# A change to a kernel

A Trainium2 kernel in raw Bass. Each change is traced through the code before it is run; then its result is given, and at the end why.

## The inputs

The reference program's inputs, by name, type and shape:

~~~text
x: float32 [4, 1024, 1024]
ctx_1024: float32 [4, 1024, 512]
L0_xattn_Wq: float32 [128, 512]
L0_xattn_bq: float32 [128]
L0_xattn_Wk: float32 [128, 512]
L0_xattn_bk: float32 [128]
L0_ffn_gate_w: float32 [8, 1024]
L0_ffn_w1: float32 [8, 704, 1024]
L0_ffn_w2: float32 [8, 1024, 704]
L0_ffn_w3: float32 [8, 704, 1024]
L0_ffn_sw1: float32 [704, 1024]
L0_ffn_sw2: float32 [1024, 704]
L0_ffn_sw3: float32 [704, 1024]
L0_ffn_expert_bias: float32 [8]
~~~

## The kernel

This version passes the check below. Parts that the changes do not touch are left out, as marked.

~~~python
from contextlib import ExitStack
import numpy as np
import concourse.bass as bass
import concourse.mybir as mybir
from concourse.alu_op_type import AluOpType as ALU
F32 = mybir.dt.float32
F32R = mybir.dt.float32r
BF16 = mybir.dt.bfloat16
I32 = mybir.dt.int32
U32 = mybir.dt.uint32
ACT = mybir.ActivationFunctionType
AX = mybir.AxisListType.X
P = 128
B, L, D = 4, 1024, 1024
TOK = B * L
NT = TOK // P
# ... lines 17 to 20 left out
E, HID = 8, 704
REST = HID - 512
PARTS = (slice(512, HID), slice(0, 512))
HC = -(-HID // P)
HTAIL = HID - (HC - 1) * P
TOPK = 2
REG = TOK + P
ET = TOPK * TOK // P + E - 1
# ... lines 29 to 38 left out
BLK = 512
NB = TOK // BLK
JT = BLK // P
NCH = 2 * HID // P
ITEMS = HC
AHEAD = 8
EBUF = 3
def nth(n, ring):
    return 16 * (n // ring + 1)
class Sems:
    def __init__(self, ctx, nc):
        def one(name):
            return ctx.enter_context(nc.semaphore(name))
        def ring(name, n):
            return [one(f"{name}{i}") for i in range(n)]
        self.c_pool, self.c_gate = one("c_pool"), one("c_gate")
        self.d_w, self.d_bias, self.d_gate, self.d_idle = ring("d_w", 2), one("d_bias"), one("d_gate"), one("d_idle")
        self.a_w, self.v_w = one("a_w"), one("v_w")
        self.d_c = [ring(f"d_c{p}_", 2) for p in (0, 1)]
        self.a_ch, self.v_cl = one("a_ch"), one("v_cl")
        self.p_u, self.a_uh, self.v_ul = one("p_u"), one("a_uh"), one("v_ul")
        self.d_spill = ring("d_spill", 3)
        self.d_k, self.d_q = ring("d_k", 2), ring("d_q", 4)
        self.p_en, self.v_max, self.a_exp, self.v_inv, self.a_att = (
            one(n) for n in ("p_en", "v_max", "a_exp", "v_inv", "a_att"))
        self.p_att, self.a_atth, self.v_attl = one("p_att"), one("a_atth"), one("v_attl")
        self.d_xt, self.a_xh, self.v_xl = ring("d_xt", 2), one("a_xh"), one("v_xl")
        self.d_x, self.v_bn, self.v_mv, self.g_ve, self.g_r, self.v_nm, self.a_xp = (
            ring("d_x", 3), one("v_bn"), one("v_mv"), one("g_ve"), one("g_r"), one("v_nm"), one("a_xp"))
        self.p_mm, self.v_x1, self.d_x1 = one("p_mm"), one("v_x1"), ring("d_x1", 3)
        self.v_bn2, self.v_mv2, self.g_ve2, self.g_r2, self.v_x2 = (
            one(n) for n in ("v_bn2", "v_mv2", "g_ve2", "g_r2", "v_x2"))
        self.p_x2t, self.a_x2t, self.d_x2t = one("p_x2t"), one("a_x2t"), ring("d_x2t", 2)
        self.d_s1, self.a_s1, self.v_s1 = ring("d_s1_", 2), one("a_s1"), one("v_s1")
        self.d_s2, self.a_s2, self.v_s2 = ring("d_s2_", 3), one("a_s2"), one("v_s2")
        self.p_up, self.a_sh, self.v_hs, self.d_h = one("p_up"), one("a_sh"), one("v_hs"), ring("d_h", 3)
        self.p_gate, self.a_lg, self.p_lg, self.v_lg, self.a_sig = (
            one(n) for n in ("p_gate", "a_lg", "p_lg", "v_lg", "a_sig"))
        self.v_rt, self.v_routed, self.p_rk, self.v_de, self.v_dest = (
            one(n) for n in ("v_rt", "v_routed", "p_rk", "v_de", "v_dest"))
        self.d_xo, self.v_xo, self.a_dsp, self.d_dsp = ring("d_xo", 2), one("v_xo"), one("a_dsp"), ring("d_dsp", 2 * TOPK)
        self.p_cnt, self.v_plan, self.d_tail, self.v_slot = one("p_cnt"), one("v_plan"), one("d_tail"), one("v_slot")
        self.d_wup, self.d_wdn, self.g_w = ring("d_wup", EBUF), ring("d_wdn", EBUF), one("g_w")
        self.d_g = ring("d_g", GR)
        self.p_ru, self.a_sil, self.v_rh = one("p_ru"), one("a_sil"), one("v_rh")
# ... lines 84 to 91 stand in the diff
    def __init__(self, nc, ctx):
        place = -(-nc.sbuf_base // 32) * 32
        def at(name, shape, dt, offset):
            return nc.alloc_sbuf_tensor_at(name, shape, dt, offset=offset)
        def size(shape, dt):
            return -(-int(np.prod(shape[1:])) * (2 if dt == BF16 else 4) // 32) * 32
        def region(name, start, room):
            used = start
            def take(n, shape, dt):
                nonlocal used
                t = at(f"{name}_{n}", shape, dt, used)
                used += size(shape, dt)
                assert used <= start + room, (name, n, used - start, room)
                return t
            return take
        keep = region("keep", place, KEEP)
        self.ident_f, self.ident_b = keep("ident_f", [P, P], F32), keep("ident_b", [P, P], BF16)
        self.ones_b, self.before = keep("ones_b", [P, P], BF16), keep("before", [P, P], BF16)
        self.zeros = keep("zeros", [P, D], BF16)
        self.g1, self.g2 = keep("g1", [P, DC, 2 * E], F32R), keep("g2", [P, DC, 2 * E], F32R)
        self.sel16, self.eb = keep("sel16", [2 * E, E], F32), keep("eb", [P, E], F32)
        self.index8, self.region = keep("index8", [P, E], F32), keep("region", [P, E], F32)
        self.eps, self.half_neg = keep("eps", [P, 1], F32), keep("half_neg", [P, 1], F32)
        self.bias = keep("bias", [P, 2], F32)
        self.dest_all, self.slot_all = keep("dest_all", [P, TOPK, NT], F32), keep("slot_all", [P, TOPK, NT], I32)
        self.mv1, self.mv2 = keep("mv1", [P, NT, 2], F32), keep("mv2", [P, NT, 2], F32)
        self.rstd1, self.rstd2, self.nm1 = (keep(n, [P, NT], F32) for n in ("rstd1", "rstd2", "nm1"))
# ... lines 119 to 123 left out
        self.table = keep("table", [1, 2, ET], I32)
        self.ends, self.order = keep("ends", [1, E], I32), keep("order", [1, E], I32)
# ... lines 126 to 133 left out
        pro = region("pro", a1, 65536)
# ... lines 135 to 140 left out
        rows = region("rows", w, 45056)
        self.xh, self.xl = ([rows(f"x{n}{p}", [P, DC, P], F32R) for p in (0, 1)] for n in "hl")
# ... lines 143 to 148 left out
        keys = region("keys", q, 28672)
# ... lines 150 to 152 left out
        spare = region("spare", s, room)
# ... lines 154 to 156 left out
        self.xt = [at("xt0", [P, 2, DC, BLK], F32R, q), at("xt1", [P, 2, DC, BLK], F32R, a1 + 24576)]
        last = region("last", a1 + 57344, 8192)
        self.st2 = [last(f"st2_{p}", [P, BLK], F32) for p in range(3)]
        self.lgt = last("lgt", [2 * E, BLK], F32)
        more = region("more", s + 4096, room - 4096)
        self.st1 = [more(f"st1_{p}", [P, BLK], F32) for p in range(2)]
        more = region("scores", w + 38912, 1024)
# ... lines 164 to 168 left out
        hid = region("hid", w, 24576)
        self.sh = [hid(f"sh{p}", [P, BLK], F32) for p in (0, 1)]
        self.hs = [hid(f"hs{p}", [P, BLK], F32) for p in range(3)]
# ... lines 172 to 181 left out
        pln = region("pln", a1 + 57344, 8192)
        self.past, self.inside = pln("past", [1, ET, E + 1], F32), pln("inside", [1, ET, E + 1], F32)
        self.index, self.row, self.turn, self.over = (pln(n, [1, ET], F32) for n in ("index", "row", "turn", "over"))
        pls = region("pls", a1 + 57344 + 7168, 1024)
        self.cnt_i, self.rows_i = pls("cnt_i", [P, E], I32), pls("rows_i", [P, 2, E], I32)
        self.tiles, self.key = pls("tiles", [P, E], F32), pls("key", [P, E], F32)
        self.base, self.first, self.until, self.move, self.rank9 = (
            pls(n, [P, E + 1], F32) for n in ("base", "first", "until", "move", "rank9"))
        self.moved, self.step = pls("moved", [P, E], F32), pls("step", [P, E], F32)
        pairs = region("pairs", s + 4096, 512)
        self.larger, self.part8 = pairs("larger", [P, E, E], F32), pairs("part8", [P, E, E], F32)
        slt = region("slt", w, 4096)
        self.part = slt("part", [P, TOPK * NT], F32)
        self.slot = [slt(f"slot{p}", [P, TOPK * NT], F32) for p in (0, 1)]
        up, down = DC * 2 * HID, HC * D
        apart = (q - a0) // 2
        every = at("we", [P, 2 * (apart // 2) + up + down + 16], BF16, a0)
        bufs = [every[:, k * (apart // 2):k * (apart // 2) + up + down] for k in range(EBUF)]
        self.w_up = [t[:, 0:up].rearrange("p (c n) -> p c n", n=2 * HID) for t in bufs]
        self.w_down = [t[:, up:up + down].rearrange("p (c n) -> p c n", n=D) for t in bufs]
        self.we = every
        self.apart = apart // 2
        rt = region("rt", w + 24576, 20480)
        self.gt = [rt(f"gt{p}", [P, DC, P], BF16) for p in range(GR)]
        self.rh = [rt(f"rh{p}", [P, HC * P], BF16) for p in (0, 1)]
        self.ht = [rt(f"ht{p}", [P, HC, P], BF16) for p in (0, 1)]
        rl = region("rl", a1 + 57344, 7168)
        self.y = [rl(f"y{p}", [P, D], BF16) for p in (0, 1)]
        self.sil = rl("sil", [P, HID], F32)
        wds = region("wds", a0 + 2 * (up + down), 53248)
# ... lines 212 to 224 stand in the diff
    def dram(name, shape, dt):
        return nc.dram_tensor(name, shape, dt, kind="Internal").ap()
    xt_d = dram("xt_d", [NB, P, DC, BLK], F32)
    x1_d = dram("x1_d", [NT, P, D], F32)
    rows_d = dram("rows_d", [GROWS, D], BF16)
    y_d = dram("y_d", [ET * P, D], BF16)
    qk_d = dram("qk_d", [NU, P, 2, GROUP], F32)
    h_d = dram("h_d", [NB, P, HC, BLK], F32)
    with ExitStack() as ctx:
        s = Sems(ctx, nc)
        m = Mem(nc, ctx)
        spilled = [u for u in range(NU) if (u % 2 == 0 and u >= 8) or (u % 2 == 1 and u >= 4)]
        spill_at = {u: n for n, u in enumerate(spilled)}
        def unit_to(u):
            g, i = u // 2, u % 2
            if u in spill_at:
                return [m.res[spill_at[u] % 3][:, hl] for hl in (0, 1)]
            half = slice((g % 2) * GROUP, (g % 2 + 1) * GROUP)
            return [(m.q0 if i else m.kbuf[g // 2])[:, hl, half] for hl in (0, 1)]
        def query(u):
            if u < BT:
                return [m.q0[:, hl, u * P:(u + 1) * P] for hl in (0, 1)]
            return [m.qring[u % 4][:, hl] for hl in (0, 1)]
        units_of = {0: (4, 5), 1: (6, 7), 2: (8,), 3: (9, 10), 4: (11,), 5: (12, 13), 6: (14,), 7: (15,), 8: ()}
        split_in = {0: (3,), 1: (4,), 2: (5,), 4: (6,), 5: (7,)}
        def energies(u):
            return m.pb if u < AHEAD and u % 2 else m.pc
        def wu_piece(k, h):
            cs = slice(4 * h, 4 * h + 4)
            return (sw13[k][:, cs, :], m.wu[k][:, 0, cs, :].rearrange("p c n -> p (c n)"),
                    m.wu[k][:, 1, cs, :].rearrange("p c n -> p (c n)"))
        def xt_piece(b, c):
            return xt_d[b][:, c, :], m.xt[b % 2][:, 0, c, :], m.xt[b % 2][:, 1, c, :]
        early = [(k, h) for k in (0, 1) for h in (0, 1)] + [(-1, c) for c in range(DC)] + \
                [(k, h) for k in range(2, 8) for h in (0, 1)]
        PAIR0 = len(early)
        def early_piece(n):
            k, h = early[n]
            return xt_piece(0, h) if k < 0 else wu_piece(k, h)
        late = []
        late_in = {}
        for b in range(NB - 1):
            for p in range(5 if b == 0 else 3):
                first = len(late)
                if p < 3:
                    late += [(b + 1, c) for c in ((0, 1, 2), (3, 4, 5), (6, 7))[p]]
                if b == 0 and p >= 2:
                    late += [(-1 - (6 + p), 0), (-1 - (6 + p), 1)]
                late_in[b, p] = range(first, len(late))
        def late_piece(n):
            k, h = late[n]
            return wu_piece(-1 - k, h) if k < 0 else xt_piece(k, h)
        dispatched = {(b, p): () for b in range(NB) for p in range(ITEMS)}
        for b in range(NB):
# ... lines 279 to 284 stand in the diff
        def sync_program(eng):
            eng.dma_start(m.raww[:, 0], wqk[:, 0]).then_inc(s.d_w[0], 16)
            for h in (0, 1):
                eng.dma_start(m.cf[0][:, 2 * h:2 * h + 2], ctxt[0][:, 2 * h:2 * h + 2]).then_inc(s.d_c[0][h], 16)
            eng.dma_start(m.bias[:], bqk).then_inc(s.d_bias, 16)
            eng.dma_start(m.raww[:, 1], wqk[:, 1]).then_inc(s.d_w[1], 16)
            for h in (0, 1):
                eng.dma_start(m.cf[1][:, 2 * h:2 * h + 2], ctxt[1][:, 2 * h:2 * h + 2]).then_inc(s.d_c[1][h], 16)
            eng.dma_start(m.graw[:], gate_w).then_inc(s.d_gate, 16)
            eng.dma_start(m.eb[:], ebias.broadcast_to([P, E])).then_inc(s.d_gate, 16)
            def load_xt(t):
                if t >= 2:
                    eng.wait_ge(s.a_xh, t - 1)
                    eng.wait_ge(s.v_xl, t - 1)
                eng.dma_start(m.xraw[t % 2][:], xt[t]).then_inc(s.d_xt[t % 2], 16)
            def load_x(t):
                if t >= 3:
                    eng.wait_ge(s.v_x2, t - 2)
                    eng.wait_ge(s.d_x1[t % 3], nth(t - 3, 3))
                eng.dma_start(m.xr[t % 3][:], x[t]).then_inc(s.d_x[t % 3], 16)
            def load_q(u):
                unit = 2 * (u // 4) + 1
                n = spill_at[unit]
                eng.wait_ge(s.d_spill[n % 3], nth(n, 3))
                if u >= 12:
                    eng.wait_ge(s.p_en, u - 3)
                eng.dma_start(m.qring[u % 4][:].bitcast(F32), qk_d[unit][:, :, (u % 4) * P:(u % 4 + 1) * P]).then_inc(
                    s.d_q[u % 4], 16)
            def load_k(b):
                eng.wait_ge(s.p_en, BT * (b - 1))
                for half in (0, 1):
                    unit = 4 * b + 2 * half
                    n = spill_at[unit]
                    eng.wait_ge(s.d_spill[n % 3], nth(n, 3))
# ... lines 319 to 339 left out
            def load_early(n):
# ... lines 341 to 343 left out
                if early[n] == (-1, 0):
                    for t in range(JT):
                        eng.wait_ge(s.d_x2t[t % 2], nth(t, 2))
# ... lines 347 to 374 left out
            def load_late(n):
# ... lines 376 to 378 left out
                if late[n][0] > 0 and late[n][1] == 0:
                    b = late[n][0]
                    for t in range(JT * b, JT * b + JT):
                        eng.wait_ge(s.d_x2t[t % 2], nth(t, 2))
                eng.dma_start(m.st2[n % 3][:].rearrange("p (c n) -> p c n", n=P) if late[n][0] < 0
                              else m.st2[n % 3][:], late_piece(n)[0]).then_inc(s.d_s2[n % 3], 16)
            def load_xo(t):
# ... lines 386 to 389 left out
                eng.wait_ge(s.d_x1[t % 3], nth(t, 3))
                eng.dma_start(m.xo[t % 2][:], x1_d[t]).then_inc(s.d_xo[t % 2], 16)
            def store_h(n):
                b, p = n // ITEMS, n % ITEMS
                eng.wait_ge(s.v_hs, n + 1)
                if p < ITEMS - 1:
                    eng.dma_start(h_d[b][:, p, :], m.hs[n % 3][:]).then_inc(s.d_h[n % 3], 16)
                else:
                    for half in (0, 1):
                        eng.dma_start(h_d[b][half * HTAIL:(half + 1) * HTAIL, p, :],
                                      m.hs[n % 3][P - HTAIL:P, :]).then_inc(s.d_h[n % 3], 16)
            def load_g(t):
                if t >= GR:
                    eng.wait_ge(s.p_ru, t - GR + 1)
                row = eng.value_load(m.table[0:1, 0, t:t + 1], min_val=0, max_val=GROWS - P)
                eng.dma_start(m.gt[t % GR][:], rows_d[bass.ds(row, P), :], transpose=True).then_inc(s.d_g[t % GR], 16)
            def first_rows():
                eng.wait_ge(s.v_plan, PLAN)
                for k in range(2 * TOPK):
                    eng.wait_ge(s.d_dsp[k], 16 * NT // 2)
                eng.wait_ge(s.d_tail, 16 * E)
                eng.wait_ge(s.d_idle, 16 * IDLE)
                for t in range(GD):
                    load_g(t)
            eng.wait_ge(s.p_mm, NT)
            for n in late_in[0, 0]:
                load_late(n)
            store_x2t(NT - 1)
            for b in range(NB):
                for p in range(ITEMS):
                    n = b * ITEMS + p
                    if (b, p) in late_in and (b, p) != (0, 0):
                        for k in late_in[b, p]:
                            load_late(k)
                    for t in dispatched[b, p]:
                        load_xo(t)
                    if b == NB - 1 and p == 0:
                        eng.wait_ge(s.v_plan, PLAN_ROWS)
                        for e in range(E):
                            row = eng.value_load(m.rows_i[0:1, 1, e:e + 1], min_val=e * REG, max_val=e * REG + TOK)
                            eng.dma_start(rows_d[bass.ds(row, P), :], m.zeros[:]).then_inc(s.d_tail, 16)
# ... lines 431 to 450 stand in the diff
                if t == 40:
                    eng.wait_ge(s.v_wd, HC + 1)
# ... lines 453 to 460 stand in the diff
                eng.dma_start(m.xd[t % 4][:], x1_d[t]).then_inc(s.d_xd[t % 4], 16)
            def store_o(t):
# ... lines 463 to 473 stand in the diff
            for t in range(NT - 4, NT):
                eng.wait_ge(s.d_o[t % 4], nth(t, 4))
        CONSTS = 12
        PLAN_ROWS = 2
        PLAN = 37
        SLOTS = 4 + 2 * E + 1
        def gpsimd_program(eng):
            eng.memset(m.ident_f[:], 0.0).then_inc(s.c_pool, 1)
            eng.memset(m.ones_b[:], 1.0).then_inc(s.c_pool, 1)
            eng.memset(m.zeros[:], 0.0).then_inc(s.c_pool, 1)
            eng.wait_ge(s.c_pool, 3)
            eng.affine_select(out=m.ident_f[:], in_=m.ident_f[:], compare_op=ALU.not_equal, fill=1.0, base=0,
                              pattern=[[-1, P]], channel_multiplier=1).then_inc(s.c_pool, 1)
            eng.affine_select(out=m.before[:], in_=m.ones_b[:], compare_op=ALU.is_gt, fill=0.0, base=0,
                              pattern=[[1, P]], channel_multiplier=-1).then_inc(s.c_pool, 1)
            eng.iota(m.index8[:], pattern=[[1, E]], base=0, channel_multiplier=0,
                     allow_small_or_imprecise_dtypes=True).then_inc(s.c_pool, 1)
            eng.iota(m.region[:], pattern=[[REG, E]], base=0, channel_multiplier=0,
                     allow_small_or_imprecise_dtypes=True).then_inc(s.c_pool, 1)
            eng.memset(m.half_neg[:], -0.5).then_inc(s.c_pool, 1)
            eng.memset(m.eps[:], EPS).then_inc(s.c_pool, 1)
            eng.wait_ge(s.c_pool, 9)
            eng.tensor_copy(m.ident_b[:], m.ident_f[:]).then_inc(s.c_pool, 1)
            eng.tensor_copy(m.sel16[:], m.ident_f[0:2 * E, 0:E]).then_inc(s.c_pool, 1)
            eng.wait_ge(s.c_pool, 11)
            eng.tensor_tensor(m.sel16[:], m.sel16[:], m.ident_f[0:2 * E, E:2 * E], ALU.add).then_inc(s.c_pool, 1)
            def rstd_rows(t):
# ... lines 501 to 520 left out
            def load_up(k, e):
                buf = (k + 2) % EBUF
                for cs in (slice(0, DC // 2), slice(DC // 2, DC)):
                    eng.dma_start(m.w_up[buf][:, cs, :],
                                  w13[bass.ds(e, 1)][:, :, cs, :].rearrange("o p c n -> p (o c) n")).then_inc(
                                      s.d_wup[buf], 16)
            def load_down(k, e):
                buf = (k + 2) % EBUF
                eng.dma_start(m.w_down[buf], w2[bass.ds(e, 1)].rearrange("o p c n -> p (o c) n")).then_inc(
                    s.d_wdn[buf], 16)
            def expert_of(k):
                return eng.value_load(m.order[0:1, k:k + 1], min_val=0, max_val=E - 1)
            for t in range(NT):
                b, j = t // JT, t % JT
                if t == (NB - 1) * JT:
                    eng.wait_ge(s.p_lg, NB)
                    eng.iota(m.index[:], pattern=[[1, ET]], base=0, channel_multiplier=0,
                             allow_small_or_imprecise_dtypes=True).then_inc(s.c_pool, 1)
                    eng.iota(m.base[:], pattern=[[REG, E + 1]], base=0, channel_multiplier=0,
                             allow_small_or_imprecise_dtypes=True).then_inc(s.c_pool, 1)
                eng.wait_ge(s.a_dsp, t + 1)
                eng.wait_ge(s.v_dest, b + 1)
                for k in range(TOPK):
                    eng.indirect_dma_start(
                        rows_d, bass.IndirectOffsetOnAxis(ap=m.dest[b % 2][:, k, j:j + 1], axis=0),
                        m.dsp[t % 2 * TOPK + k][:], None).then_inc(s.d_dsp[t % 2 * TOPK + k], 16)
            def loaded(k):
                eng.wait_ge(s.d_wup[(k + 2) % EBUF], 32 * (k // EBUF + 1))
                eng.sem_inc(s.g_w, 1)
                eng.wait_ge(s.d_wdn[(k + 2) % EBUF], 16 * (k // EBUF + 1))
                eng.sem_inc(s.g_w, 1)
            for p in (0, 1):
                eng.memset(m.rh[p][:, HID:HC * P], 0.0).then_inc(s.c_pad, 1)
            for t in range(GD):
# ... lines 555 to 583 stand in the diff
            eng.wait_ge(s.v_slot, SLOTS)
            for t in range(NT):
                if t >= 3:
                    eng.wait_ge(s.v_s, 2 * (t - 2))
                for k in range(TOPK):
                    eng.indirect_dma_start(
                        m.yd[t % 3][:, k], None, y_d,
                        bass.IndirectOffsetOnAxis(ap=m.slot_all[:, k, t:t + 1], axis=0)).then_inc(s.d_yd[t % 3], 16)
        def scalar_program(eng):
            def split_ctx(g):
                for h in (0, 1):
                    eng.wait_ge(s.d_c[g % 2][h], nth(g, 2))
                    if g >= 2:
                        eng.wait_ge(s.p_u, 2 * g - 2)
                    eng.copy(m.ch[g % 2][:, 2 * h:2 * h + 2], m.cf[g % 2][:, 2 * h:2 * h + 2]).then_inc(s.a_ch, 1)
            def unit_high(u):
                if u in spill_at and spill_at[u] >= 3:
                    n = spill_at[u]
                    eng.wait_ge(s.d_spill[n % 3], nth(n - 3, 3))
                eng.wait_ge(s.p_u, u + 1)
                eng.activation(unit_to(u)[0], m.pa[:, u % 2], ACT.Identity,
                               bias=m.bias[:, u % 2:u % 2 + 1]).then_inc(s.a_uh, 1)
            def exponent(u):
                eng.wait_ge(s.v_max, u + 1)
                if u >= 2:
                    eng.wait_ge(s.p_att, u - 1)
                    eng.wait_ge(s.v_inv, u - 1)
                eng.activation(m.expd[u % 2][:], energies(u)[:].rearrange("p h n -> p (h n)"), ACT.Exp,
# ... lines 612 to 616 left out
            def att_high(u):
                b = u // BT
                eng.wait_ge(s.p_att, u + 1)
                if b == 1:
                    eng.wait_ge(s.p_u, NU)
                    eng.wait_ge(s.v_ul, NU)
                    for n in range(len(spilled) - 3, len(spilled)):
                        eng.wait_ge(s.d_spill[n % 3], nth(n, 3))
                if b >= 2:
                    eng.wait_ge(s.p_mm, BT * (b - 1))
                eng.copy(m.att[b % 2][:, 0, :, (u % BT) * P:(u % BT + 1) * P],
                         m.pd[:].rearrange("p h (c n) -> p (h c) n", n=P)).then_inc(s.a_atth, 1)
            def x_high(t):
                eng.wait_ge(s.d_xt[t % 2], nth(t, 2))
                if t >= 2:
                    eng.wait_ge(s.p_mm, t - 1)
                eng.copy(m.xh[t % 2][:], m.xraw[t % 2][:]).then_inc(s.a_xh, 1)
# ... lines 634 to 637 left out
            def x2t_copy(t):
                eng.wait_ge(s.p_x2t, t + 1)
                if t == 0:
                    for n in range(len(spilled) - 3, len(spilled)):
                        eng.wait_ge(s.d_spill[n % 3], nth(n, 3))
                else:
                    eng.wait_ge(s.d_x2t[(t - 1) % 2], nth(t - 1, 2))
                eng.copy(m.x2t[:], m.pd[:].rearrange("p h (c n) -> p (h c) n", n=P)).then_inc(s.a_x2t, 1)
            def early_high(n):
# ... lines 647 to 651 left out
                eng.wait_ge(s.d_s1[n % 2], nth(n, 2))
                eng.copy(early_piece(n)[1], m.st1[n % 2][:]).then_inc(s.a_s1, 1)
            for i in (0, 1):
                eng.wait_ge(s.d_w[i], 16)
                eng.copy(m.w_h[:, i], m.raww[:, i]).then_inc(s.a_w, 1)
# ... lines 657 to 680 left out
            eng.copy(m.g2[:], m.graw[:]).then_inc(s.c_gate, 1)
# ... lines 682 to 698 left out
            def late_high(n):
                if late[n][0] > 1 and late[n][1] == 0:
                    eng.wait_ge(s.p_up, ITEMS * (late[n][0] - 1))
                eng.wait_ge(s.d_s2[n % 3], nth(n, 3))
                eng.copy(late_piece(n)[1], m.st2[n % 3][:]).then_inc(s.a_s2, 1)
            def silu(n):
                bank = (m.pa, m.pb)[n % 2]
                eng.wait_ge(s.p_up, n + 1)
                if n >= 2:
                    eng.wait_ge(s.v_hs, n - 1)
                if n % ITEMS < ITEMS - 1:
                    eng.activation(m.sh[n % 2][:], bank[:, 0], ACT.Silu).then_inc(s.a_sh, 1)
                else:
                    eng.activation(m.sh[n % 2][P - HTAIL:P], bank[0:HTAIL, 0], ACT.Silu).then_inc(s.a_sh, 1)
            def logits_out(b):
# ... lines 714 to 716 left out
                eng.copy(m.lgt[:], m.pc[0:2 * E, 0]).then_inc(s.a_lg, 1)
# ... lines 718 to 720 left out
            def rows_out(t):
# ... lines 722 to 724 left out
                if t >= 2:
                    for k in range(TOPK):
                        eng.wait_ge(s.d_dsp[to + k], nth(t - 2, 2))
                elif t == 1:
                    eng.wait_ge(s.a_x2t, NT)
                    eng.wait_ge(s.d_x2t[(NT - 1) % 2], nth(NT - 1, 2))
                eng.activation(m.dsp[to][:], m.xo[t % 2][:], ACT.Copy, scale=m.wsc[b % 2][:, 0, j:j + 1])
                eng.activation(m.dsp[to + 1][:], m.xo[t % 2][:], ACT.Copy,
                               scale=m.wsc[b % 2][:, 1, j:j + 1]).then_inc(s.a_dsp, 1)
            logits_out(0)
            for b in range(NB):
                for p in range(ITEMS):
                    for k in late_in.get((b, p), ()):
                        late_high(k)
                    silu(ITEMS * b + p)
                    if b == 0 and p == 0:
                        exp_neg(0)
                    if p == 2 and b + 1 < NB:
                        logits_out(b + 1)
                    if p == 3 and b + 1 < NB:
                        exp_neg(b + 1)
                    for t in dispatched[b, p]:
                        rows_out(t)
            def routed_silu(t):
                eng.wait_ge(s.p_ru, t + 1)
                gates = (m.pc[:, 1, 0:REST], m.pc[:, 0])
                for i, cols in enumerate(PARTS):
                    if t >= 1:
                        eng.wait_ge(s.v_rh, 2 * (t - 1) + i + 1)
                    eng.activation(m.sil[:, cols], gates[i], ACT.Silu).then_inc(s.a_sil, 1)
            def y_left(t):
                eng.wait_ge(s.p_dn, t + 1)
# ... lines 757 to 780 stand in the diff
            def split_ctx(g):
                for h in (0, 1):
                    eng.wait_ge(s.a_ch, 2 * g + h + 1)
                    eng.tensor_tensor(m.cl[g % 2][:, 2 * h:2 * h + 2], m.cf[g % 2][:, 2 * h:2 * h + 2],
                                      m.ch[g % 2][:, 2 * h:2 * h + 2].bitcast(F32), ALU.subtract).then_inc(s.v_cl, 1)
            def unit_low(u):
                high, low = unit_to(u)
                eng.wait_ge(s.a_uh, u + 1)
                eng.scalar_tensor_tensor(low, m.pa[:, u % 2], m.bias[:, u % 2:u % 2 + 1], high.bitcast(F32),
                                         ALU.add, ALU.subtract).then_inc(s.v_ul, 1)
            def maximum(u):
                eng.wait_ge(s.p_en, u + 1)
                if u >= 2:
                    eng.wait_ge(s.a_exp, u - 1)
                eng.tensor_reduce(m.nmax[u % 2][:], energies(u)[:].rearrange("p h n -> p (h n)"), AX, ALU.max,
                                  negate=True).then_inc(s.v_max, 1)
            def inverse(u):
                eng.wait_ge(s.a_exp, u + 1)
                if u >= 2:
                    eng.wait_ge(s.a_att, u - 1)
                eng.reciprocal(m.rinv[u % 2][:], m.rsum[u % 2][:]).then_inc(s.v_inv, 1)
            def att_low(u):
                b = u // BT
                cols = slice((u % BT) * P, (u % BT + 1) * P)
                eng.wait_ge(s.a_atth, u + 1)
                eng.tensor_tensor(m.att[b % 2][:, 1, :, cols], m.pd[:].rearrange("p h (c n) -> p (h c) n", n=P),
                                  m.att[b % 2][:, 0, :, cols].bitcast(F32), ALU.subtract).then_inc(s.v_attl, 1)
# ... lines 808 to 811 left out
            def row_stats(t):
                eng.wait_ge(s.d_x[t % 3], nth(t, 3))
# ... lines 814 to 836 left out
            def normal(t):
# ... lines 838 to 840 left out
                else:
                    for n in range(len(spilled) - 3, len(spilled)):
                        eng.wait_ge(s.d_spill[n % 3], nth(n, 3))
# ... lines 844 to 914 left out
            def product(n):
                bank = (m.pa, m.pb)[n % 2]
                eng.wait_ge(s.a_sh, n + 1)
                if n >= 3:
                    eng.wait_ge(s.d_h[n % 3], stored(n - 3))
                if n % ITEMS < ITEMS - 1:
                    eng.tensor_tensor(m.hs[n % 3][:], m.sh[n % 2][:], bank[:, 1], ALU.mult).then_inc(s.v_hs, 1)
                else:
                    eng.tensor_tensor(m.hs[n % 3][P - HTAIL:P], m.sh[n % 2][P - HTAIL:P], bank[P - HTAIL:P, 0],
# ... lines 924 to 976 left out
            def destinations(b):
                eng.wait_ge(s.p_rk, b + 1)
                stride(eng.tensor_tensor(
                    m.rank[:], m.pc[:, 1, JT * E:2 * JT * E].rearrange("p (j e) -> p j e", e=E),
                    m.region[:].unsqueeze(1).broadcast_to([P, JT, E]), ALU.add))
# ... lines 982 to 988 left out
            def row_normal(t):
                eng.wait_ge(s.d_xo[t % 2], nth(t, 2))
                eng.tensor_scalar(m.xo[t % 2][:], m.xo[t % 2][:], m.mv2[:, t, 0:1], m.rstd2[:, t:t + 1],
                                  ALU.subtract, ALU.mult).then_inc(s.v_xo, 1)
            def plan():
# ... lines 994 to 1016 left out
                mark(eng.tensor_scalar(m.until[:, E:E + 1], m.first[:, E:E + 1], 0.0, float(ET), ALU.mult, ALU.add))
# ... lines 1018 to 1027 left out
                of_tiles = m.index[:].unsqueeze(2).broadcast_to([1, ET, E + 1])
                def of_experts(a):
                    return a[0:1].unsqueeze(1).broadcast_to([1, ET, E + 1])
# ... lines 1031 to 1069 left out
            for b in range(NB):
                for p in range(ITEMS):
                    for k in late_in.get((b, p), ()):
                        late_low(k)
                    product(ITEMS * b + p)
# ... lines 1075 to 1080 left out
                    if p == 3 and b + 1 < NB:
                        route(b + 1)
                    if p == 5 and b + 1 < NB:
                        destinations(b + 1)
                    if b == NB - 2 and p == 5:
                        plan()
            def ht_out(t):
                eng.wait_ge(s.p_ht, t + 1)
                if t >= 2:
                    eng.wait_ge(s.p_dn, t - 1)
                eng.tensor_copy(m.ht[t % 2][:].rearrange("p c n -> p (c n)"),
                                m.pd[:, 1].bitcast(BF16)[:, 0:HC * P]).then_inc(s.v_ht, 1)
            def routed_product(t):
                if t >= 2:
                    eng.wait_ge(s.p_ht, t - 1)
                ups = (m.pc[:, 1, REST:2 * REST], m.pa[:, 0])
                for i, cols in enumerate(PARTS):
                    eng.wait_ge(s.a_sil, 2 * t + i + 1)
                    eng.tensor_tensor(m.rh[t % 2][:, cols], m.sil[:, cols], ups[i], ALU.mult).then_inc(s.v_rh, 1)
            def y_right(t):
                eng.wait_ge(s.p_dn, t + 1)
                if t >= 2:
                    eng.wait_ge(s.d_y[t % 2], nth(t - 2, 2))
                eng.tensor_copy(m.y[t % 2][:, 512:], m.pb[:, 1]).then_inc(s.v_y, 1)
            def wd_low(c):
                eng.wait_ge(s.a_wd, c + 1)
                if c < HC - 1:
                    eng.tensor_tensor(m.wd_l[:, c], m.wd_raw[:, c], m.wd_h[:, c].bitcast(F32),
                                      ALU.subtract).then_inc(s.v_wd, 1)
                else:
                    eng.tensor_tensor(m.wd_l[0:HTAIL, c], m.wd_raw[0:HTAIL, c], m.wd_h[0:HTAIL, c].bitcast(F32),
                                      ALU.subtract).then_inc(s.v_wd, 1)
                    eng.tensor_tensor(m.wd_l[HTAIL:P, c], m.wd_h[HTAIL:P, c].bitcast(F32),
# ... lines 1114 to 1122 stand in the diff
                if t >= 1:
                    ht_out(t - 1)
                routed_product(t)
                if t >= 1:
                    y_right(t - 1)
                if 10 <= t < 10 + HC:
                    wd_low(t - 10)
                if 20 <= t < 20 + E + 2:
                    next(slot_steps)
                if 60 <= t < 63:
                    hidden_low(t - 60)
            ht_out(ET - 1)
            y_right(ET - 1)
            def gathered(t):
                eng.wait_ge(s.d_xd[t % 4], nth(t, 4))
                eng.wait_ge(s.d_yd[t % 3], TOPK * nth(t, 3))
                for k in range(TOPK):
                    eng.tensor_tensor(m.xd[t % 4][:], m.xd[t % 4][:], m.yd[t % 3][:, k], ALU.add).then_inc(s.v_s, 1)
                    eng.wait_ge(s.v_s, 2 * t + k + 1)
            def summed(t):
                eng.wait_ge(s.p_dd, t + 1)
                eng.tensor_tensor(m.xd[t % 4][:], (m.pa, m.pc)[t % 2][:].rearrange("p h n -> p (h n)"),
                                  m.xd[t % 4][:], ALU.add).then_inc(s.v_o, 1)
            for t in range(NT):
                gathered(t)
                if t + 3 < NT:
                    hidden_low(t + 3)
                summed(t)
        def tensor_program(eng):
# ... lines 1152 to 1169 left out
            def energy(u):
# ... lines 1171 to 1173 left out
                else:
                    eng.wait_ge(s.d_q[u % 4], nth(u - 8, 4))
# ... lines 1176 to 1181 left out
                elif u >= 2:
# ... lines 1183 to 1185 left out
                for q, hl, first, last in ((qh, 0, True, False), (qh, 1, False, False), (ql, 0, False, True)):
                    for h in (0, 1):
                        ins = eng.matmul(energies(u)[:, h], q, kb[:, hl, h * 512:(h + 1) * 512],
# ... lines 1189 to 1208 left out
            def sums(t, chunks, halves=(0, 1)):
                b = t // BT
                o = (m.pa, m.pb)[t % 2]
                for c in chunks:
                    for x, hl, first, last in ((m.xh, 0, True, False), (m.xh, 1, False, False),
                                               (m.xl, 0, False, True)):
                        for h in halves:
                            ins = eng.matmul(o[:, h], x[t % 2][:, c, :],
                                             m.att[b % 2][:, hl, c, h * 512:(h + 1) * 512],
# ... lines 1218 to 1228 left out
            for t in range(NT):
# ... lines 1230 to 1236 left out
                if t == 0:
# ... lines 1238 to 1242 left out
                    continue
# ... lines 1244 to 1253 left out
            def hidden(n):
                b, p = n // ITEMS, n % ITEMS
# ... lines 1256 to 1261 left out
                elif p == 0:
# ... lines 1263 to 1268 left out
                chunks = (2 * p, 2 * p + 1) if p < ITEMS - 1 else (2 * p,)
# ... lines 1270 to 1274 left out
                ins.then_inc(s.p_up, 1)
# ... lines 1276 to 1297 left out
            def ranks(b):
# ... lines 1299 to 1301 left out
                if b == NB - 1:
                    eng.matmul(m.pc[:, 1, 2 * JT * E:2 * JT * E + E], m.ones_b[:], m.seen[NB % 2][:, 0, :],
# ... lines 1304 to 1309 left out
            for b in range(NB):
                for p in range(ITEMS):
                    hidden(ITEMS * b + p)
# ... lines 1313 to 1318 left out
                    if b + 1 < NB:
# ... lines 1320 to 1325 left out
            def plan_of(t):
                both = eng.value_load(m.table[0:1, 1, t:t + 1], min_val=0, max_val=(EBUF - 1) * m.apart * E + E - 1)
                turn, place = both & (E - 1), both >> 3
                return place, turn * 2 + 1, turn * 2 + 2
            def routed_up(t, place, up_loaded):
                eng.wait_ge(s.g_w, up_loaded)
                eng.wait_ge(s.d_g[t % GR], nth(t, GR))
# ... lines 1333 to 1339 left out
                ins.then_inc(s.p_ru, 1)
            def routed_down(t, place, down_loaded):
                eng.wait_ge(s.g_w, down_loaded)
                eng.wait_ge(s.v_ht, t + 1)
                if t >= 1:
                    eng.wait_ge(s.a_y, t)
                    eng.wait_ge(s.v_y, t)
                for c in range(HC):
                    for i in (0, 1):
                        ins = eng.matmul(m.pb[:, i], m.ht[t % 2][:, c, :],
                                         m.we[:, bass.ds(place + (DC * 2 * HID + c * D + i * 512), 512)], start=c == 0, stop=c == HC - 1)
                ins.then_inc(s.p_dn, 1)
            def ht_turn(t):
# ... lines 1353 to 1358 left out
                for c in range(HC):
# ... lines 1360 to 1362 left out
            eng.wait_ge(s.v_hs, NB * ITEMS - 1)
            eng.wait_ge(s.a_x2t, NT)
            for t in range(ET):
# ... lines 1366 to 1371 left out
            routed_down(ET - 1, *before)
            def second(t):
                to = (m.pa, m.pc)[t % 2]
                eng.wait_ge(s.v_hl, 2 * (t + 1))
                if t >= 2:
                    eng.wait_ge(s.v_o, t - 1)
                hh, hl = m.hh[t % 3], m.hl[t % 3]
                passes = [(h, w, c) for c in range(HC - 1)
                          for h, w in ((hh, m.wd_h), (hh, m.wd_l), (hl, m.wd_h))]
                passes += [(hh, m.wd_h, HC - 1), (hh, m.wd_l, HC - 1)]
# ... lines 1382 to 1386 left out
            eng.wait_ge(s.v_wd, HC + 1)
# ... lines 1388 to 1397 left out
def kernel(x, ctx_1024, L0_xattn_Wq, L0_xattn_bq, L0_xattn_Wk, L0_xattn_bk, L0_ffn_gate_w, L0_ffn_w1, L0_ffn_w2,
# ... lines 1399 to 1402 left out
    pad = HC * P - HID
    w2 = np.concatenate([L0_ffn_w2.transpose(0, 2, 1), np.zeros((E, pad, D), L0_ffn_w2.dtype)], axis=1)
    whole = HID // P * P
# ... lines 1406 to 1409 left out
    inputs = {
# ... lines 1411 to 1417 left out
        "w2": np.ascontiguousarray(w2.reshape(E, HC, P, D).transpose(0, 2, 1, 3)),
        "sw13": np.ascontiguousarray(sup.reshape(NCH, P, DC, P).transpose(0, 3, 2, 1)),
        "sw2": np.concatenate([L0_ffn_sw2.T, L0_ffn_sw2.T[HID - HTAIL:]]).reshape(HC, P, D),
# ... lines 1421 to 1429 left out
~~~

## The check

Each version is built for the chip and then run in the instruction-level simulator with its race detector on. The run must end, and the outputs must be finite and agree with the reference within bounds. A version can fail by a data race, a semaphore race, a deadlock, NaN or inf, wrong values, a read of memory that it has not written, or a refusal by the build. The simulator fills memory that was never written with NaN and refuses most reads of bytes that still belong to an earlier tile. The race detector takes semaphore waits and drains, with what follows from them, as order. Queue order serves between TensorE's matmuls and transposes, except in the row-tile case below; on another engine it does not order a compute instruction's write after an earlier compute instruction's read, whatever the distance. It also counts as data races, when nothing orders them, two engines on one PSUM bank and 32-partition quadrant, reads included; two matmuls from different row tiles of one tiling mode into one bank and quadrant; and two Pool instructions in which different Q7 cores both read or both write the same 16 partitions, the cores being counted from each operand's start partition. A wait on an engine's compute instruction covers its earlier compute instructions. Most reads of SBUF or PSUM bytes last written under another tensor's name are refused, padding included.

## Change 1, to the kernel above

~~~diff
--- before.py
+++ after.py
@@ -84,8 +84,9 @@
         self.p_ht, self.v_ht, self.p_dn, self.a_y, self.v_y, self.d_y = (
             one("p_ht"), one("v_ht"), one("p_dn"), one("a_y"), one("v_y"), ring("d_y", 2))
         self.c_pad, self.g_turn = one("c_pad"), one("g_turn")
+        self.d_h0 = ring("d_h0_", 3)
         self.d_wd, self.a_wd, self.v_wd = one("d_wd"), one("a_wd"), one("v_wd")
-        self.d_hb, self.a_hh, self.v_hl = ring("d_hb", 3), one("a_hh"), one("v_hl")
+        self.d_hb, self.a_hh, self.v_hl = ring("d_hb", 2), one("a_hh"), one("v_hl")
         self.d_xd, self.d_yd, self.v_s, self.p_dd, self.v_o, self.d_o = (
             ring("d_xd", 4), ring("d_yd", 3), one("v_s"), one("p_dd"), one("v_o"), ring("d_o", 4))
 class Mem:
@@ -212,13 +213,15 @@
         self.wd_h, self.wd_l = wds("wd_h", [P, HC, D], F32R), wds("wd_l", [P, HC, D], F32R)
         self.wd_raw = at("wd_raw", [P, HC, D], F32, w)
         dh = region("dh", w + 16896, 7680)
-        self.hb = [wds("hb2", [P, HC, P], F32), dh("hb0", [P, HC, P], F32), dh("hb1", [P, HC, P], F32)]
+        self.h0 = [wds("h0_2", [P, HC, P], F32), dh("h0_0", [P, HC, P], F32), dh("h0_1", [P, HC, P], F32)]
         hs = region("hsplit", w, 16896)
         self.hh = [hs(f"hh{p}", [P, HC, P], F32R) for p in range(3)]
         self.hl = [hs(f"hl{p}", [P, HC - 1, P], F32R) for p in range(3)]
         late = region("late", a0, 2 * (up + down))
         self.xd = [late(f"xd{p}", [P, D], F32) for p in range(4)]
         self.yd = [late(f"yd{p}", [P, TOPK, D], BF16) for p in range(3)]
+        blocks = region("blocks", q, 24576)
+        self.hb = [blocks(f"hb{p}", [P, HC, BLK], F32) for p in (0, 1)]
         self.pa, self.pb, self.pc, self.pd = (
             ctx.enter_context(nc.psum_tensor(f"ps_{n}", [P, 2, 512], F32)) for n in "abcd")
 def build(nc, x, xt, ctxt, wqk, bqk, gate_w, ebias, w13, w2, sw13, sw2, out):
@@ -279,6 +282,10 @@
             for j in range(JT):
                 at = (b, j + 2) if b == 0 else (b, j) if b < NB - 1 else (b - 1, ITEMS - 1) if j < 2 else (b, 0)
                 dispatched[at] += (JT * b + j,)
+        def units(t):
+            if t < JT:
+                return m.h0[t % 3][:]
+            return m.hb[t // JT % 2][:, :, (t % JT) * P:(t % JT + 1) * P]
         def stored(n):
             slot = n % 3
             return sum(32 if k % ITEMS == ITEMS - 1 else 16 for k in range(slot, n + 1, 3))
@@ -431,20 +438,13 @@
                     if b == NB - 1 and p == 1:
                         first_rows()
                     store_h(n)
-            def load_hb(t):
+            def load_h0(t):
                 if t >= 3:
                     eng.wait_ge(s.v_hl, 2 * (t - 2))
-                eng.dma_start(m.hb[t % 3][:], h_d[t // JT][:, :, (t % JT) * P:(t % JT + 1) * P]).then_inc(
-                    s.d_hb[t % 3], 16)
-            def store_y(t):
-                eng.wait_ge(s.a_y, t + 1)
-                eng.wait_ge(s.v_y, t + 1)
-                eng.dma_start(y_d[t * P:(t + 1) * P, :], m.y[t % 2][:]).then_inc(s.d_y[t % 2], 16)
+                eng.dma_start(m.h0[t % 3][:], h_d[0][:, :, t * P:(t + 1) * P]).then_inc(s.d_h0[t % 3], 16)
             for t in range(ET):
                 if t + GD < ET:
                     load_g(t + GD)
-                if t >= 1:
-                    store_y(t - 1)
                 if t == 3:
                     for c in range(HC):
                         eng.dma_start(m.wd_raw[:, c], sw2[c]).then_inc(s.d_wd, 16)
@@ -453,8 +453,11 @@
                     for k in range(3):
                         eng.wait_ge(s.d_h[k], stored(NB * ITEMS - 3 + k))
                     for n in range(3):
-                        load_hb(n)
-            store_y(ET - 1)
+                        load_h0(n)
+            def load_hb(b):
+                if b >= 3:
+                    eng.wait_ge(s.v_hl, 2 * JT * (b - 1))
+                eng.dma_start(m.hb[b % 2][:], h_d[b]).then_inc(s.d_hb[b % 2], 16)
             def load_xd(t):
                 if t >= 4:
                     eng.wait_ge(s.d_o[t % 4], nth(t - 4, 4))
@@ -463,11 +466,14 @@
                 eng.wait_ge(s.v_o, t + 1)
                 eng.dma_start(out[t], m.xd[t % 4][:]).then_inc(s.d_o[t % 4], 16)
             eng.wait_ge(s.p_dn, ET)
+            load_h0(3)
             for t in range(4):
                 load_xd(t)
+            load_hb(1)
+            load_hb(2)
             for t in range(NT):
-                if t + 3 < NT:
-                    load_hb(t + 3)
+                if t % JT == JT - 1 and JT <= t and t // JT + 2 < NB:
+                    load_hb(t // JT + 2)
                 store_o(t)
                 if t + 4 < NT:
                     load_xd(t + 4)
@@ -555,29 +561,20 @@
                 eng.wait_ge(s.d_g[t], 16)
             eng.wait_ge(s.v_plan, PLAN)
             eng.wait_ge(s.p_up, ITEMS * (NB - 1))
-            e = expert_of(0)
-            load_up(0, e)
-            load_down(0, e)
-            eng.wait_ge(s.p_up, ITEMS * (NB - 1) + 3)
-            e = expert_of(1)
-            load_up(1, e)
-            load_down(1, e)
-            eng.wait_ge(s.p_up, ITEMS * NB)
-            e = expert_of(2)
-            load_up(2, e)
-            load_down(2, e)
             for k in range(E):
                 if k >= EBUF:
                     last = eng.value_load(m.ends[0:1, k - EBUF:k - EBUF + 1], min_val=1, max_val=ET)
-                    e = expert_of(k)
+                e = expert_of(k)
+                if k >= EBUF:
                     eng.wait_ge(s.p_ru, last)
                     eng.sem_inc(s.g_turn, 1)
-                    load_up(k, e)
+                elif k >= 1:
+                    eng.wait_ge(s.p_ru, 2)
+                load_up(k, e)
+                if k >= EBUF:
                     eng.wait_ge(s.p_dn, last)
                     eng.sem_inc(s.g_turn, 1)
-                    load_down(k, e)
-                    loaded(k)
-                    continue
+                load_down(k, e)
                 loaded(k)
             eng.wait_ge(s.d_y[0], nth(ET - 1, 2))
             eng.wait_ge(s.d_y[1], nth(ET - 2, 2))
@@ -757,24 +754,34 @@
                 if t >= 2:
                     eng.wait_ge(s.d_y[t % 2], nth(t - 2, 2))
                 eng.copy(m.y[t % 2][:, 0:512], m.pb[:, 0]).then_inc(s.a_y, 1)
+            def store_y(t):
+                eng.wait_ge(s.a_y, t + 1)
+                eng.wait_ge(s.v_y, t + 1)
+                eng.dma_start(y_d[t * P:(t + 1) * P, :], m.y[t % 2][:]).then_inc(s.d_y[t % 2], 16)
             def wd_high(c):
                 if c == 0:
                     eng.wait_ge(s.d_wd, 16 * HC)
                 eng.copy(m.wd_h[:, c], m.wd_raw[:, c]).then_inc(s.a_wd, 1)
             def hidden_high(t):
-                eng.wait_ge(s.d_hb[t % 3], nth(t, 3))
+                b = t // JT
+                if b == 0:
+                    eng.wait_ge(s.d_h0[t % 3], nth(t, 3))
+                else:
+                    eng.wait_ge(s.d_hb[b % 2], nth(b - 1, 2) if b % 2 else nth(b - 2, 2))
                 if t >= 3:
                     eng.wait_ge(s.p_dd, t - 2)
-                eng.copy(m.hh[t % 3][:], m.hb[t % 3][:]).then_inc(s.a_hh, 1)
+                eng.copy(m.hh[t % 3][:], units(t)).then_inc(s.a_hh, 1)
             for t in range(ET):
                 routed_silu(t)
                 if t >= 1:
                     y_left(t - 1)
+                    store_y(t - 1)
                 if 10 <= t < 10 + HC:
                     wd_high(t - 10)
                 if 60 <= t < 63:
                     hidden_high(t - 60)
             y_left(ET - 1)
+            store_y(ET - 1)
             for t in range(3, NT):
                 hidden_high(t)
         def vector_program(eng):
@@ -1114,9 +1121,9 @@
                                       m.wd_h[HTAIL:P, c].bitcast(F32), ALU.subtract).then_inc(s.v_wd, 1)
             def hidden_low(t):
                 eng.wait_ge(s.a_hh, t + 1)
-                eng.tensor_tensor(m.hl[t % 3][:], m.hb[t % 3][:, 0:HC - 1],
+                eng.tensor_tensor(m.hl[t % 3][:], units(t)[:, 0:HC - 1],
                                   m.hh[t % 3][:, 0:HC - 1].bitcast(F32), ALU.subtract).then_inc(s.v_hl, 1)
-                eng.tensor_tensor(m.hh[t % 3][HTAIL:P, HC - 1], m.hb[t % 3][HTAIL:P, HC - 1],
+                eng.tensor_tensor(m.hh[t % 3][HTAIL:P, HC - 1], units(t)[HTAIL:P, HC - 1],
                                   m.hh[t % 3][HTAIL:P, HC - 1].bitcast(F32), ALU.subtract).then_inc(s.v_hl, 1)
             slot_steps = slots()
             for t in range(ET):
~~~

### Trace

1. The diff, hunk by hunk.
- `Sems`: adds the `d_h0` ring of 3 and cuts `d_hb` from 3 to 2.
- `Mem`: the old `hb` buffers become `h0`, same places. New `hb` is two [P, HC, BLK] F32 tensors at `q`.
- `build`: adds `units(t)`, choosing an `h0` slot for t < 4 and a slice of `hb` otherwise.
- Sync: `load_hb(t)` becomes `load_h0(t)`, `store_y` leaves, and a block-wise `load_hb(b)` is called at new places.
- Pool: loads of experts 0 to 2 join the loop, with `p_ru >= 2` replacing the `p_up` 45 and 48 waits.
- Scalar: gains `store_y`; `hidden_high` waits on `d_h0` or `d_hb`.
- Vector: `hidden_low` reads `units(t)`.

2. Names and counts. The ring `d_h` makes d_h0, d_h1, d_h2, while the new one makes d_h0_0 to d_h0_2, so no name repeats. The net growth is 2 semaphores on roughly 145, below the 256 on the core, of which some are reserved.

3. Space of `blocks`. One `hb` is 6 * 512 * 4 = 12288 bytes and two are 24576, exactly the room. `bufs[2]` starts at element `2 * (apart // 2)`, which is byte `q`, and spans (11264 + 6144) * 2 = 34816 bytes. So the new `hb` lies wholly inside expert buffer 2, over bytes where `xt0` and the keys lived earlier.

4. Can an expert load or a matmul still touch buffer 2 when `load_hb(1)` writes? Sync first runs `eng.wait_ge(s.p_dn, ET)`, so every routed matmul has finished. Expert k uses buffer (k + 2) % 3: k = 0, 3, 6 are in buffer 2. The last load there is k = 6. Pool waits for both parts of it before raising `g_w` to 14, and the last expert's tiles wait for 15 and 16. `xd` at `a0` rests on the later k = 7 load in the same chain. The overlap is ordered.

5. Are all bytes of `hb` written before reading? `load_hb` copies all of `h_d[b]`. Chunks 0 to 4 are stored with 128 rows, and chunk 5 as two halves of HTAIL = 64 rows. Sync waits for `stored(45..47)` on all three `d_h` semaphores before `load_h0(0)`, hence before every block load. The padding rows are therefore real data under the name hb.

6. Block semaphores by hand. Block 1 goes to hb[1] and `d_hb[1]`=16, block 2 to hb[0] and `d_hb[0]`=16. The reader waits `nth(b-1, 2)` for odd b: 16, 32, 48, 64 for 1, 3, 5, 7. For even b it is `nth(b-2, 2)`: 16, 32, 48 for 2, 4, 6. These equal the running totals.

7. Reuse. Calls occur at t = 7, 11, 15, 19, 23 for b = 3, 4, 5, 6, 7; every block is loaded once. b = 3 waits `v_hl >= 16`, which means `hidden_low(7)` ended, the last reader of block 1. That also implies `hidden_high(7)` passed its semaphore wait and finished its copy through `a_hh`. b = 7 waits 48, meaning `hidden_low(23)`, the last unit of block 5. No older wait can be met by the new increment.

8. Can Sync block there for ever? At t = 7, `hidden_low(7)` runs in Vector's trip 4, which needs xd(4), loaded at Sync's t = 0. Unit 12, first of block 3, is needed in Vector's trip 9, after this load. At t = 23 the wait is met in Vector trip 20, needing xd(20) from Sync t = 16. No cycle.

9. `h0`. Units 0 to 2 bring each `d_h0` to 16. `load_h0(3)` waits `v_hl >= 2`, so both reads of h0[0] are over, then takes `d_h0[0]` to 32 = `nth(3, 3)`. `hidden_high(3)` waits for that and `p_dd` 1, and `second(0)` needs only `v_hl` 2. It closes without depending on unit 3.

10. Operands. `units(t)` gives [P, 6, 128], with the 0:5 cut matching `hl` [P, 5, P]. The tail slice [64:128, 5] starts at partition 64 in both inputs and the output, so the Vector inputs share a quadrant.

11. `store_y` on Scalar. Trip t does `routed_silu(t)`, `y_left(t-1)`, then waits `a_y >= t`, `v_y >= t`. Could Vector be waiting on Scalar? Its `ht_out(t-1)` has preceded the `p_dn` that Scalar just met; `routed_product(t)` needs `a_sil` 2t+2, issued before; `y_right(t-1)` needs `p_dn` t and `store_y(t-3)`. All are earlier. At t = 10 and t = 60, Vector wants `a_wd` and `a_hh` only after `y_right`, so Scalar has been released. The DMA reads `y` after completion waits on both writers, and each `d_y` has one transfer in flight. ET = 64 + 7 = 71, so Pool's final waits of `nth(70, 2)` and `nth(69, 2)` still match.

12. What did Sync lose with `store_y`? It lost `a_y >= 3`, `v_y >= 3` before the `wd_raw` loads at t = 3. `wd_raw` covers w to w + 24576, where sh and hs were. Sync has already waited `v_hs` 48 in `store_h(47)`, covering Vector's product and through it `a_sh` 48, and first_rows waited all dispatch DMAs. The last `store_h` reads of hs were never covered by `a_y` or `v_y`, since no routed line shown waits on `d_h`; that relation is unchanged by the move. The `h0_0` and `h0_1` bytes over `wd_raw` are covered by `v_wd >= HC + 1` at t = 40.

13. Pool loads. k = 0 keeps `p_up >= 42`, ending reads of xt0 by block 6. k = 1 goes to buffer 0 over `wu`, and k = 2 to buffer 1 over `xt1`. `p_ru >= 2` follows all 48 hidden units in PE order, so it is stronger than the removed waits.

14. Can `p_ru >= 2` starve? Tiles 0 and 1 need only `g_w >= 1` if both belong to turn 0, and `loaded(0)` raises it to 2 before the wait. A one-tile first expert would deadlock. The ordering lines are left out; `larger` and `order` point to ranking by size, and 8192 rows over 8 experts average 8 tiles. For k >= 3, the `ends` waits follow `loaded(2)`, leaving turns 1 and 2 available to PE.

15. Weighing. The riskiest new access is the `hb` write over expert buffer 2, closed by `eng.wait_ge(s.p_dn, ET)` with the `g_w` chain. The remaining doubts are a one-tile first expert and the unseen lines of the plan. No fault follows from the printed code; the forecast is a pass.

Verdict before the run: it passes the check (chance of passing: 85 in 100).

### Result

The version failed with a data race.

~~~text
RaceCondition: Single-core race (core 0)
WRITE(wd_raw_203) without proper synchronization with prior op READ(hid_hs2_147) that updates d_h2 to 384, but this WRITE only waited on d_h2 >= 352. Both are SDMA packets (numbered per (queue, engine) ring, over the whole run, in the order their producers registered them): prior is packets on HWDGE queue of SP (qSPDynamicHW) engines 0,1,2,3,4,5,6,7,8,9,10,11,12,13,14,15 (#371 on engine 0); current is packets on HWDGE queue of SP (qSPDynamicHW) engines 0,1,2,3,4,5,6,7,8,9,10,11,12,13,14,15 (#378 on engine 0): the two DMAs spray these bytes over their engines differently (or the simulator does  [cut]
Prior Instruction I-1338 :  SP DMACopy out=[dt.float32@h_d_set+2951680:[[3072, 64], [1, 512]]] in=[dt.float32@hid_hs2_147_set+32768:[[512, 64], [1, 512]]] queue=qSPDynamicHW mode=Copy oob_is_err=True cce_op=AluOpType.bypass single_packet=False ant_dge_precooked=False  update:S[d_h2]+=16
Current Instruction I-1400 :  SP DMACopy out=[dt.float32@wd_raw_203_set+2048:[[6144, 128], [1, 1024]]] in=[dt.float32@in_sw2_set+262144:[[1024, 128], [1, 1024]]] queue=qSPDynamicHW mode=Copy oob_is_err=True cce_op=AluOpType.bypass single_packet=False ant_dge_precooked=True  update:S[d_wd]+=16
~~~

## Trying a fix

The message, cut after its spray remark, sets `wd_raw[:, 2]` (sw2 offset 262144) against `store_h(47)`'s second half, reading `hs[2]` and raising `d_h2` to 384. Chunk 2 covers w + 8192 onward, where `hs[2]` lies. The only wait reached is `product(47)`'s `stored(44)` = 352. Before the change, `store_y(2)` held SP until `y_left(2)` and `y_right(2)` had seen `store_y(0)` complete; on SP's rings that put the older reads behind it. Removing `store_y` from Sync lost this; step 12 wrongly called the relation unchanged. A repair must wait for the last stores on all three `d_h` before the `wd_raw` loads. Chunk 1 covers `hs[0]` and `hs[1]`, equally unwaited. Moving the t = 40 waits to t = 3 covers these and still precedes `load_h0`, leaving `store_y` on Scalar.

~~~diff
--- before.py
+++ after.py
@@ -447,10 +447,10 @@
                     load_g(t + GD)
                 if t == 3:
+                    for k in range(3):
+                        eng.wait_ge(s.d_h[k], stored(NB * ITEMS - 3 + k))
                     for c in range(HC):
                         eng.dma_start(m.wd_raw[:, c], sw2[c]).then_inc(s.d_wd, 16)
                 if t == 40:
                     eng.wait_ge(s.v_wd, HC + 1)
-                    for k in range(3):
-                        eng.wait_ge(s.d_h[k], stored(NB * ITEMS - 3 + k))
                     for n in range(3):
                         load_h0(n)
~~~

The waits reach 256, 256 and 384, the full totals of `d_h`, so every read of `hs` is over before `wd_raw` is written. All those stores are issued before the trip loop, so no deadlock arises, and `h_d` stays ordered for `load_h0` and `load_hb`. What remains is another order that `store_y` gave through SP's rings, in left-out tensors, or a first expert with one tile against `p_ru >= 2`. Neither shows in the printed code; a pass is likely. Chance of passing: 83 in 100.

The patched version passed the check.

The pass confirms that full `d_h` totals before the `wd_raw` loads cure the race; the patched version was not run on a chip. "A repair must wait for the last stores on all three `d_h`" is too wide: the run stopped at chunk 2, and stores 45 and 46 span 128 partitions like chunk 1, so ring order likely covered them. That `p_ru >= 2` cannot starve rests on left-out lines, and the run shows it for this routing alone.

## Why change 1 failed

Ring order puts a later packet's write after an earlier packet's read, and orders nothing across engines. By the Trainium skill's DMA page, a 64-partition store spreads over 16 engines, while a 128-partition load puts partitions 64–127 on engines 8–15. Before the change, the completion of `store_y(0)` on all 16 rings bridged this. On a chip a late store could send `sw2` values to `h_d`; whether the timing ever allows it was not run.

The trace in hindsight. Step 12 reached the exact spot and dismissed it: "that relation is unchanged by the move." It looked only for a wait naming `d_h` and did not follow the completion of a later DMA on the same queue, which `y_left` waits for through `d_y` and `store_y` brought back to Sync through `a_y`.

Even without this link, the step had itself stated an overlap of `wd_raw` with hs and no completion wait for the last stores. `v_hs` 48 proves that `hs` was written, not that its DMA read had ended. In the failing version the first `d_h` waits for the final stores stood at `if t == 40`, after the loads at `if t == 3`; the patched version moves them. The block counts of steps 6 to 8 recount correctly.

To carry over. When a store moves to another issuing queue, follow the completion wait on that store back to the old queue. It may have been the only proof that earlier DMAs there had finished reading a buffer about to be reused, and queue order gives none where the two transfers spread a partition over different engines.
